# A change to a kernel

A Trainium2 kernel in raw Bass. Each change is traced through the code before it is run; then its result is given, and at the end why.

## The inputs

The reference program's inputs, by name, type and shape:

~~~text
x: float32 [32, 128, 256]
ctx_1024: float32 [32, 128, 256]
fside_BxSxS2_0: float32 [32, 128, 128]
mask_BxS2_ff1: float32 [32, 128]
L0_attn_Wq: float32 [256, 256]
L0_attn_Wk: float32 [256, 256]
L0_attn_Wv: float32 [256, 256]
L0_attn_Wo: float32 [256, 256]
L0_xattn_Wq: float32 [256, 256]
L0_xattn_bq: float32 [256]
L0_xattn_Wk: float32 [256, 256]
L0_xattn_bk: float32 [256]
L0_xattn_Wv: float32 [256, 256]
L0_xattn_bv: float32 [256]
L0_xattn_Wo: float32 [256, 256]
L0_xattn_bo: float32 [256]
L0_ffn_w_gate: float32 [1024, 256]
L0_ffn_w_up: float32 [1024, 256]
L0_ffn_w_down: float32 [256, 1024]
~~~

## The kernel

This version passes the check below. Parts that the changes do not touch are left out, as marked.

~~~python
from contextlib import ExitStack
import numpy as np
import concourse.bass as bass
from concourse import mybir
F32 = mybir.dt.float32
F32R = mybir.dt.float32r
F16 = mybir.dt.float16
BF16 = mybir.dt.bfloat16
ALU = mybir.AluOpType
ACT = mybir.ActivationFunctionType
AXX = mybir.AxisListType.X
P = 128
B, T, D = 32, 128, 256
H, DH = 16, 16
KT = D // P
INNER = 1024
IT = INNER // P
HG = 4
# ... lines 19 to 24 stand in the diff
NEG = -1e30
MAGIC = 1.5 * 2.0 ** 23
# ... lines 27 to 31 left out
class Unit:
    def __init__(self, i, u):
        self.i, self.u = i, u
    def n(self, k=0, times=1):
        return self.i * (4 * times) + (self.u + k) * times
    def half(self, k, times):
        return self.i * (2 * times) + (self.u + k) // 2 * times
    def par(self, k=0):
        return (self.u + k) % 2
    def pair_par(self, k=0):
        return (self.u + k) // 2 % 2
    def has(self, k):
        return not isinstance(self.i, int) or 0 <= 4 * self.i + self.u + k < B
# ... lines 45 to 52 left out
def at(t, n):
    return isinstance(t.i, int) and 4 * t.i + t.u == n
# ... lines 55 to 57 left out
def link(eng, ins, sem, value):
    ins.then_inc(sem, 1)
    eng.wait_ge(sem, value)
# ... lines 61 to 68 left out
        for s, part in enumerate(PART_OF_SLOT[name[0]]):
# ... lines 70 to 74 left out
def projection_block(nc, m, a):
    with ExitStack() as ctx:
        def sb(name, shape, dt):
            return ctx.enter_context(nc.sbuf_tensor(name, shape, dt))
        def sem(name):
            return ctx.enter_context(nc.semaphore(name))
        TOK = GB * T
        WEIGHTS = ("wq1", "wk2", "wk1", "wv1", "wv2")
# ... lines 83 to 89 stand in the diff
        h_split = [[sb(f"ht_{part}{j}", [P, KT, TOK], F32R) for part in ("hi", "lo")] for j in range(2)]
        k_full = sb("k_full", [P, KT, TOK], F32)
        k_split = [sb(f"k_{part}", [P, KT, TOK], F32R) for part in ("hi", "lo")]
        v_full = sb("v_full", [P, GB, D], F32)
        part = {n: [sb(f"{n}_parts{j}", [P, 2, KT, TOK], F16) for j in range(2)] for n in ("q1", "k1", "k2")}
# ... lines 95 to 100 left out
        ident_in, w_in, b_in, masks_in, const_step = sem("ident_in"), sem("w_in"), sem("b_in"), sem("masks_in"), sem("const_step")
        half_set, ones_set, w_hi, w_lo = sem("half_set"), sem("ones_set"), sem("w_hi"), sem("w_lo")
        x_in = [sem(f"x_in{j}") for j in range(2)]
        c_in = [sem(f"c_in{j}") for j in range(2)]
# ... lines 105 to 114 left out
        PASSES = ((0, 0), (0, 1), (1, 0))
# ... lines 116 to 161 left out
        def _(pe):
            def turn(i, v):
# ... lines 164 to 166 left out
                for k in range(KT):
                    for b in range(GB):
                        last = nc.tensor.transpose(m.bank[6 + k][:, b * T:(b + 1) * T],
                                                   h[:, b, k * P:(k + 1) * P], m.ident[:, :])
                    last.then_inc(t_ps, 1)
            def width_major(w, data, banks, done):
                products = [(wp, dp, k) for wp, dp in PASSES for k in range(KT)]
                for mt in range(KT):
                    for s, (wp, dp, k) in enumerate(products):
                        last = nc.tensor.matmul(m.bank[banks + mt][:, :], w_split[w][wp][:, k, mt * P:(mt + 1) * P],
                                                data[dp][:, k, :], start=(s == 0), stop=(s == len(products) - 1))
                    last.then_inc(done, 1)
            def token_major(w, data, banks, done):
                products = [(wp, dp, k) for wp, dp in PASSES for k in range(KT)]
                for b in range(GB):
                    for s, (wp, dp, k) in enumerate(products):
                        last = nc.tensor.matmul(m.bank[banks + b // 2][:, b % 2 * D:(b % 2 + 1) * D],
# ... lines 184 to 215 left out
        def _(act):
# ... lines 217 to 225 left out
            def unit(i, v, more):
# ... lines 227 to 236 left out
                for mt in range(KT):
                    act.wait_ge(k_ps, j * 2 + mt + 1)
                    nc.scalar.copy(part["k1"][v][:, 0, mt, :], m.bank[mt][:, :]).then_inc(k_hi, 1)
                act.wait_ge(k2_full, j * 2 + 2)
                for mt in range(KT):
                    nc.scalar.copy(k_split[0][:, mt, :], k_full[:, mt, :]).then_inc(kr_hi, 1)
                for c in range(2):
                    act.wait_ge(v_ps, j * 2 + c + 1)
                    nc.scalar.copy(v_self[v][:, 2 * c:2 * c + 2, :, 0, 0:DH],
                                   m.bank[4 + c][:, :].rearrange("p (b h d) -> p b h d", h=H, d=DH)).then_inc(v_hi, 1)
# ... lines 247 to 249 left out
                for c in range(2):
                    act.wait_ge(v2_full, j * 2 + c + 1)
# ... lines 252 to 268 stand in the diff
            for n in WEIGHTS[:2]:
                nc.scalar.copy(w_split[n][0][:, :, :], w_raw[n][:, :, :]).then_inc(w_hi, 1)
            turned(0, 0)
            for n in WEIGHTS[2:]:
                nc.scalar.copy(w_split[n][0][:, :, :], w_raw[n][:, :, :]).then_inc(w_hi, 1)
            act.wait_ge(b_in, 32)
            over_groups(act, unit)
            act.wait_ge(const_step, 3)
        @block.vector
        def _(dve):
# ... lines 279 to 304 left out
            def unit(i, v, more):
# ... lines 306 to 326 left out
                for c in range(2):
                    dve.wait_ge(v_hi, j * 2 + c + 1)
                    nc.vector.tensor_tensor(v_self[v][:, 2 * c:2 * c + 2, :, 1, 0:DH],
                                            m.bank[4 + c][:, :].rearrange("p (b h d) -> p b h d", h=H, d=DH),
                                            v_self[v][:, 2 * c:2 * c + 2, :, 0, 0:DH], ALU.subtract).then_inc(v_lo, 1)
                if more:
                    turned_rest(i + (v + 1) // 2, (v + 1) % 2)
                for c in range(2):
                    dve.wait_ge(v2_ps, j * 2 + c + 1)
                    wait(dve, v2_lo, j * 2)
                    nc.vector.tensor_tensor(v_full[:, 2 * c:2 * c + 2, :],
                                            m.bank[2 + c][:, :].rearrange("p (b d) -> p b d", d=D),
                                            bias_v[:, :].unsqueeze(1).to_broadcast([P, 2, D]),
                                            ALU.add).then_inc(v2_full, 1)
            for j in range(2):
# ... lines 342 to 348 stand in the diff
            norm(0, 0)
            turned_rest(0, 0)
# ... lines 351 to 353 left out
        def _(pool):
# ... lines 355 to 358 left out
            def rest(out, full, lead, of, done):
                for k in range(KT):
                    pool.wait_ge(lead, of + k + 1)
                    nc.gpsimd.tensor_tensor(out[1][:, k, :], full[:, k, :], out[0][:, k, :].bitcast(F32),
                                            ALU.subtract).then_inc(done, 1)
# ... lines 364 to 396 left out
def attention_block(nc, m, a, cross):
# ... lines 398 to 401 left out
    with ExitStack() as ctx:
        def sb(name, shape, dt):
            return ctx.enter_context(nc.sbuf_tensor(f"{tag}_{name}", shape, dt))
        def sem(name):
            return ctx.enter_context(nc.semaphore(f"{tag}_{name}"))
        s_bank, st_bank = m.bank[0:2], m.bank[2:4]
# ... lines 408 to 418 stand in the diff
        l_safe = sb("l_safe", [P, H], F32)
        l_inv = sb("l_inv", [P, H], F32)
        y = sb("y", [P, D], F32)
# ... lines 422 to 432 left out
        s_ready, max_done, nm_step, nm_ready = sem("s_ready"), sem("max_done"), sem("nm_step"), sem("nm_ready")
        mt_ps, mt_ready, st_ready, exp_done, pl_done = (
            sem("mt_ps"), sem("mt_ready"), sem("st_ready"), sem("exp_done"), sem("pl_done"))
# ... lines 436 to 441 stand in the diff
            pos_n = [sb(f"pos_n{j}", [P, T], F32R) for j in range(2)]
            pos_full = sb("pos_full", [P, T], F32)
# ... lines 444 to 452 stand in the diff
            prod_scale = [sb(f"prod_scale{j}", [P, 1], F32) for j in range(2)]
            down_scale = [sb(f"down_scale{j}", [P, 1], F32) for j in range(2)]
            row_scale = sb("row_scale", [P, 1], F32)
            h_round = sb("h_round", [P, D], F32)
# ... lines 457 to 464 left out
            ident_ready, posn_ready, post_step, post_mid, post_ready = (
                sem("ident_ready"), sem("posn_ready"), sem("post_step"), sem("post_mid"), sem("post_ready"))
            hr_ready = sem("hr_ready")
            gs_ready, gu_ps, th_done, a_step, c_done, q_step, cr_ready, cq_ready, ct_ps, ct_ready, d_ps, out_ready, out_done = (
                sem("gs_ready"), sem("gu_ps"), sem("th_done"), sem("a_step"), sem("c_done"), sem("q_step"),
                sem("cr_ready"), sem("cq_ready"), sem("ct_ps"), sem("ct_ready"), sem("d_ps"), sem("out_ready"), sem("out_done"))
        else:
            h_t = [sb(f"h_t{j}", [P, KT, 2 * T], F32) for j in range(2)]
            q_full = sb("q_full", [P, KT, 2 * T], F32)
            q_part = [sb(f"q_part{j}", [P, 2, KT, 2 * T], F16) for j in range(2)]
# ... lines 475 to 481 stand in the diff
            wo_hi, wo_lo, ones_set = sem("wo_hi"), sem("wo_lo"), sem("ones_set")
            sizes_done, sums_done, w_step = sem("sizes_done"), sem("sums_done"), sem("w_step")
# ... lines 484 to 490 stand in the diff
            ]
        block = ctx.enter_context(nc.Block())
# ... lines 493 to 542 left out
        def _(pe):
            def scores(t, k, g):
                bank, par, half = s_bank[g % 2], t.pair_par(k), t.par(k) * T
                wait(pe, max_done, t.n(k, NG) + g - 1)
                if g == 0:
                    pe.wait_ge(stack_in[par], pair_count(t, k))
                    if cross:
                        wait(pe, mt_ready, t.n(k))
                    if cross:
                        pe.wait_ge(posn_ready, t.n(k + 1))
                if cross:
                    nc.tensor.matmul(bank[:, :], ident_r[:, :], over_heads(pos_n[t.par(k)][:, :]),
                                     start=True, stop=False, skip_group_check=True)
                else:
                    nc.tensor.matmul(bank[:, :], m.ident_bf[:, :], over_heads(m.causal[:, 0, :]),
# ... lines 558 to 565 stand in the diff
                slots = 2 * SLOTS * 16
                if isinstance(t.i, int):
                    return slots * ((4 * t.i + t.u + k) // 4 + 1) + stacks_before
                return t.i * slots + slots * ((t.u + k) // 4 + 1) + stacks_before
            def turned_scores(t, g):
# ... lines 571 to 579 stand in the diff
                    nc.tensor.matmul(bank[:, :], ident_r[:, :], over_heads(pos_lo[t.par()][:, :]),
                                     start=False, stop=False, skip_group_check=True)
                else:
                    nc.tensor.matmul(bank[:, :], m.ident_bf[:, :], over_heads(m.causal[:, 1, :]),
# ... lines 584 to 599 stand in the diff
                    pe.wait_ge(v_in[t.par(k)], t.half(k, 16) + 16 + v_before)
                    wait(pe, y_ready, t.n(k))
                for j in range(HG):
                    hd = g * HG + j
# ... lines 604 to 607 left out
                    last = nc.tensor.matmul(out, p_lo[:, hd, :], vh, start=False, stop=True)
                if g == NG - 1:
                    last.then_inc(pv_done, 1)
            def turn_y(t):
# ... lines 612 to 616 left out
                for k in range(KT):
                    last = nc.tensor.transpose(w_bank[:, k * T:(k + 1) * T], y[:, k * P:(k + 1) * P], m.ident[:, :])
                last.then_inc(yt_ps, 1)
            def project(t):
                pe.wait_ge(yt_ready, t.n(0))
                if not cross and at(t, 1):
                    pe.wait_ge(wo_lo, 2)
                products = [(y_part, w_part, k) for k in range(KT)
# ... lines 625 to 635 stand in the diff
                if not cross and t.has(-3):
                    pe.wait_ge(ht_ready, t.n(-2))
                if not cross and t.u % 2 == 0 and t.has(-4):
                    pe.wait_ge(q_full_ready, t.half(-2, 1))
                if cross and t.has(-3):
                    pe.wait_ge(c_done, t.n(-2, 2))
                for k in range(KT):
                    if cross:
                        last = nc.tensor.transpose(ht_bf[:, k * T:(k + 1) * T], hq[:, k * P:(k + 1) * P], m.ident_bf[:, :])
                    else:
                        last = nc.tensor.transpose(g_bank[:, k * T:(k + 1) * T], h[:, k * P:(k + 1) * P], m.ident[:, :])
                last.then_inc(ht_ps, 1)
            def cross_queries(t):
# ... lines 649 to 651 left out
                for mt in range(KT):
                    for k in range(KT):
                        last = nc.tensor.matmul(g_bank[:, mt * 2 * T:(mt + 1) * 2 * T],
# ... lines 655 to 657 left out
            def gate_up(t, j):
# ... lines 659 to 661 left out
                for w, bank in (("gate", g_bank), ("up", u_bank)):
                    for k in range(KT):
                        last = nc.tensor.matmul(bank[:, :], hq_t[:, k, :], m.ternary[w][:, k, j * 512:(j + 1) * 512],
                                                start=(k == 0), stop=(k == KT - 1))
                last.then_inc(gu_ps, 1)
            def turn_c(t):
# ... lines 668 to 670 left out
                for j in range(IT):
                    last = nc.tensor.transpose(w_bf[:, j * T:(j + 1) * T], cq[:, j * P:(j + 1) * P], m.ident_bf[:, :])
# ... lines 673 to 676 left out
            def down(t):
# ... lines 678 to 680 left out
                else:
                    wait(pe, out_mid, t.n(-4))
                for j in range(IT):
                    last = nc.tensor.matmul(s_bank[1][:, 0:D], cq_t[:, j, :], m.ternary["down"][:, j, :],
                                            start=(j == 0), stop=(j == IT - 1))
                last.then_inc(d_ps, 1)
            def self_unit(t):
                nxt, cur, prev = t.has(1), t.has(0), t.has(-1)
                if nxt:
                    scores(t, 1, 0)
# ... lines 691 to 697 stand in the diff
                    weighted_values(t, -1, 2)
                if nxt:
                    scores(t, 1, 1)
                if cur:
# ... lines 702 to 704 left out
                if nxt:
                    scores(t, 1, 2)
# ... lines 707 to 723 stand in the diff
                    cross_queries(t)
            def cross_unit(t):
                nxt, cur, prev = t.has(1), t.has(0), t.has(-1)
                if nxt:
# ... lines 728 to 752 left out
                    gate_up(t, 1)
# ... lines 754 to 770 stand in the diff
            turn_max(first, 1)
            over_units(pe, cross_unit if cross else self_unit, DRAIN)
        @block.scalar
# ... lines 774 to 780 stand in the diff
                nc.scalar.activation(p_hi[:, g * HG:(g + 1) * HG, :], bank, ACT.Exp)
                wait(act, pl_done, t.n(0, NG) + g - 1)
                nc.scalar.activation(p_full[g % 2][:, :, :], bank, ACT.Exp).then_inc(exp_done, 1)
            def turned_rows(t):
                act.wait_ge(ht_ps, t.n(-1))
                rows = ht_bf if cross else g_bank
                half = t.par(-2) * T
                dst = hq_t[:, :, :] if cross else h_t[t.pair_par(-2)][:, :, half:half + T]
                nc.scalar.copy(dst, rows[:, 0:D].rearrange("p (k t) -> p k t", t=T)).then_inc(ht_ready, 1)
            def turned_y(t):
                act.wait_ge(yt_ps, t.n(0))
                nc.scalar.copy(yt_full[:, :, :], w_bank[:, 0:D].rearrange("p (k t) -> p k t", t=T))
                nc.scalar.copy(yt_hi[:, :, :], w_bank[:, 0:D].rearrange("p (k t) -> p k t", t=T)).then_inc(yt_mid, 1)
# ... lines 794 to 799 left out
            def output(t):
                act.wait_ge(d_ps, t.n(-3))
                wait(act, out_ready, t.n(-4))
                nc.scalar.activation(ffn_out[:, :], s_bank[1][:, 0:D], ACT.Copy,
                                     scale=down_scale[t.par(-4)][:, :]).then_inc(out_mid, 1)
# ... lines 805 to 810 left out
            def self_unit(t):
                nxt, cur, prev = t.has(1), t.has(0), t.has(-1)
# ... lines 813 to 816 left out
                if prev:
# ... lines 818 to 827 stand in the diff
                    nc.scalar.copy(q_part[t.pair_par(-3)][:, 0, :, :], q_full[:, :, :]).then_inc(q_hi, 1)
            def cross_unit(t):
                nxt, cur, prev = t.has(1), t.has(0), t.has(-1)
# ... lines 831 to 837 left out
                if t.has(-4):
                    act.wait_ge(ct_ps, t.n(-3))
                    nc.scalar.copy(cq_t[:, :, :], w_bf[:, :].rearrange("p (j t) -> p j t", t=T)).then_inc(ct_ready, 1)
# ... lines 841 to 846 left out
                if t.has(-3):
# ... lines 848 to 861 stand in the diff
                    output(t)
            def side_lead(t, k):
                act.wait_ge(post_step, t.n(k + 1))
                wait(act, st_ready, t.n(k - 1, NG))
                nc.scalar.copy(pos_hi[t.par(k)][:, :], pos_full[:, :]).then_inc(post_mid, 1)
            def stored_count(t):
                return t.i * 32 + (t.u - 3) // 4 * 32 + 32
            if cross:
                side_lead(Unit(0, -1), 1)
            else:
# ... lines 872 to 877 stand in the diff
                                  a[n].rearrange("(k p) n -> p k n", p=P)).then_inc(ffn_in, 16)
# ... lines 879 to 881 left out
                for n in ("wo1", "wo2"):
                    nc.scalar.copy(m.split[n][0][:, :, :], wo_raw[n][:, :, :]).then_inc(wo_hi, 1)
            over_units(act, cross_unit if cross else self_unit, DRAIN)
        @block.vector
        def _(dve):
            def row_max(t, k, g):
                dve.wait_ge(s_ready, t.n(k, NG) + g + 1)
                if g == 0:
                    wait(dve, nm_ready, t.n(k))
                nc.vector.tensor_reduce(neg_max[:, g * HG:(g + 1) * HG],
                                        s_bank[g % 2][:, :].rearrange("p (h t) -> p h t", t=T), AXX, ALU.max,
# ... lines 893 to 902 stand in the diff
                nc.vector.tensor_scalar(l_safe[:, :], yv[:, :, DH], 1e-9, None, ALU.max).then_inc(y_step, 1)
# ... lines 904 to 906 left out
            def normalise(t):
                dve.wait_ge(y_step, t.n(-1, 2) + 2)
                nc.vector.tensor_tensor(heads(y[:, :]), yv[:, :, 0:DH],
                                        l_inv[:, :].unsqueeze(2).to_broadcast([P, H, DH]), ALU.mult).then_inc(y_ready, 1)
            def residual(t):
# ... lines 912 to 917 stand in the diff
                    ins = nc.vector.tensor_tensor(x, w_bank[:, D:2 * D], x, ALU.add)
# ... lines 919 to 941 left out
            def product_factor(t):
                nc.vector.scalar_tensor_tensor(out=prod_scale[t.par(-2)][:, :], in0=amax[:, :], scalar=amax[:, :],
                                               in1=m.prod_col[:, :], op0=ALU.mult, op1=ALU.mult).then_inc(gs_ready, 1)
# ... lines 945 to 993 left out
            def ternary_weight(j):
# ... lines 995 to 997 left out
                link(dve, nc.vector.tensor_scalar(m.ternary[FFN[j]][:, :, :].rearrange("p k n -> p (k n)"), r, -1.0, None,
                                                  ALU.max), w_step, 8 + 3 * j)
            def mask_rows():
                dve.wait_ge(misc_in, 16 * len(misc))
                link(dve, nc.vector.tensor_scalar(m.key_neg[:, :], m.key_neg[:, :], 0.0, NEG, ALU.is_equal, ALU.mult), w_step, 15)
# ... lines 1003 to 1011 stand in the diff
                    dve.wait_ge(x_step, t.n(-2, LN) + 1)
                if nxt:
                    row_max(t, 1, 0)
                if post:
# ... lines 1016 to 1052 left out
            def cross_unit(t):
                nxt, prev, post, ffn = t.has(1), t.has(-1), t.has(-2), t.has(-3)
# ... lines 1055 to 1079 left out
                if post:
                    row_ranges(t)
                if nxt:
# ... lines 1083 to 1102 stand in the diff
                    product_factors(t)
                    down_factor(t)
                    round_product(t)
                if prev:
                    residual(t)
# ... lines 1108 to 1116 stand in the diff
            split_rest(first, 1)
            over_units(dve, cross_unit if cross else self_unit, DRAIN)
        @block.gpsimd
        def _(pool):
            def side_rows(t, k):
                par = t.par(k)
                pool.wait_ge(rawn_in[par], t.half(k, 16) + 16)
                wait(pool, s_ready, t.n(k - 1, NG))
                nc.gpsimd.tensor_tensor(pos_n[par][:, :], raw_n[par][:, :], m.key_neg[:, bass.ts(t.n(k), T)],
                                        ALU.add).then_inc(posn_ready, 1)
            def side_turned(t, k):
                pool.wait_ge(rawt_in[t.par(k)], t.half(k, 16) + 16)
                nc.gpsimd.tensor_tensor(pos_full[:, :], raw_t[t.par(k)][:, :],
                                        m.key_col[:, bass.ds(t.n(k), 1)].to_broadcast([P, T]),
                                        ALU.add).then_inc(post_step, 1)
            def side_rest(t, k):
                pool.wait_ge(post_mid, t.n(k + 1))
                nc.gpsimd.tensor_tensor(pos_lo[t.par(k)][:, :], pos_full[:, :], pos_hi[t.par(k)][:, :].bitcast(F32),
                                        ALU.subtract).then_inc(post_ready, 1)
            def turned_y_rest(t):
# ... lines 1137 to 1142 stand in the diff
                nc.gpsimd.tensor_tensor(x, x, ffn_out[:, :], ALU.add).then_inc(out_ready, 1)
            def rsqrt(t):
                pool.wait_ge(ve_ready, t.n(-1))
                nc.gpsimd.tensor_tensor(ve[:, :], mv[:, 1:2], m.eps_col[:, :], ALU.add).then_inc(pool_step, 1)
                pool.wait_ge(pool_step, t.n(-1))
                nc.gpsimd.tensor_tensor(rstd[:, :], ve[:, :], m.minus_half[:, 0:1], ALU.pow).then_inc(rs_ready, 1)
            def rests(t, g):
                pool.wait_ge(exp_done, t.n(0, NG) + g + 1)
                nc.gpsimd.tensor_tensor(p_lo[:, g * HG:(g + 1) * HG, :], p_full[g % 2][:, :, :],
                                        p_hi[:, g * HG:(g + 1) * HG, :], ALU.subtract).then_inc(pl_done, 1)
            def unit(t):
                cur = t.has(0)
# ... lines 1155 to 1164 left out
                if cur:
                    rests(t, 1)
                if t.has(-1):
# ... lines 1168 to 1173 stand in the diff
                if cross and t.has(-4):
                    output(t)
                if not cross and t.u % 2 and t.has(-3):
                    pool.wait_ge(q_hi, t.half(-1, 1))
                    nc.gpsimd.tensor_tensor(q_part[t.pair_par(-3)][:, 1, :, :], q_full[:, :, :],
                                            q_part[t.pair_par(-3)][:, 0, :, :], ALU.subtract).then_inc(q_lo, 1)
            if cross:
                first = Unit(0, -1)
                side_rows(first, 1)
                side_rows(first, 2)
                side_turned(first, 1)
# ... lines 1185 to 1190 stand in the diff
                                            ALU.subtract).then_inc(wo_lo, 1)
            over_units(pool, unit, DRAIN)
def build(nc, a):
    m = Memory()
    with ExitStack() as ctx:
        def sb(name, shape, dt):
# ... lines 1197 to 1220 stand in the diff
        attention_block(nc, m, a, cross=False)
        attention_block(nc, m, a, cross=True)
def constants():
# ... lines 1224 to 1237 stand in the diff
        "mask": mask_BxS2_ff1, "mask_t": np.asarray(mask_BxS2_ff1).T,
        "wq1": np.asarray(L0_attn_Wq).T, "wk1": np.asarray(L0_attn_Wk).T,
        "wv1": np.asarray(L0_attn_Wv).T, "wo1": np.asarray(L0_attn_Wo).T,
        "wq2": np.asarray(L0_xattn_Wq).T, "wk2": np.asarray(L0_xattn_Wk).T,
        "wv2": np.asarray(L0_xattn_Wv).T, "wo2": np.asarray(L0_xattn_Wo).T,
# ... lines 1243 to 1249 stand in the diff
    a = {n[3:]: nc.dram_tensor(n, v.shape, mybir.dt.from_np(v.dtype), kind="ExternalInput").ap() for n, v in arrays.items()}
    a["out"] = nc.dram_tensor("out_x", (B, T, D), F32, kind="ExternalOutput").ap()
# ... lines 1252 to 1254 left out
~~~

## The check

Each version is built for the chip and then run in the instruction-level simulator with its race detector on. The run must end, and the outputs must be finite and agree with the reference within bounds. A version can fail by a data race, a semaphore race, a deadlock, NaN or inf, wrong values, a read of memory that it has not written, or a refusal by the build. The simulator fills memory that was never written with NaN and refuses most reads of bytes that still belong to an earlier tile. The race detector takes semaphore waits and drains, with what follows from them, as order. Queue order serves between TensorE's matmuls and transposes, except in the row-tile case below; on another engine it does not order a compute instruction's write after an earlier compute instruction's read, whatever the distance. It also counts as data races, when nothing orders them, two engines on one PSUM bank and 32-partition quadrant, reads included; two matmuls from different row tiles of one tiling mode into one bank and quadrant; and two Pool instructions in which different Q7 cores both read or both write the same 16 partitions, the cores being counted from each operand's start partition. A wait on an engine's compute instruction covers its earlier compute instructions. Most reads of SBUF or PSUM bytes last written under another tensor's name are refused, padding included.

## Change 1, to the kernel above

~~~diff
--- before.py
+++ after.py
@@ -19,6 +19,8 @@
 NG = H // HG
 VW = DH + 1
 SLOTS = 4
+STACK = SLOTS * DH + 2
+SHIFT = 256.0
 PART_OF_SLOT = {"q": (0, 0, 1, 1), "k": (0, 1, 0, 1)}
 EPS = 1e-5
 SCALE = DH ** -0.5
@@ -83,7 +85,7 @@
         w_raw = {n: sb("raw_" + n, [P, KT, D], F32) for n in WEIGHTS}
         w_split = {n: [sb(f"{n}_{part}", [P, KT, D], F32R) for part in ("hi", "lo")] for n in WEIGHTS}
         bias_k, bias_v = sb("bias_k", [P, KT], F32), sb("bias_v", [P, D], F32)
-        consts, sel_raw = sb("consts", [P, 2 * P], F32), sb("sel_raw", [2 * H, H * P], F32)
+        consts = sb("consts", [P, 2 * P], F32)
         ctx_t = [sb(f"ctx_t{j}", [P, KT, TOK], F32) for j in range(2)]
         ctx_split = [[sb(f"ctx_{part}{j}", [P, KT, TOK], F32R) for part in ("hi", "lo")] for j in range(2)]
         h = sb("h", [P, GB, D], F32)
@@ -252,17 +254,16 @@
                     nc.scalar.copy(v_cross[v][:, 2 * c:2 * c + 2, :, 0, 0:DH],
                                    v_full[:, 2 * c:2 * c + 2, :].rearrange("p b (h d) -> p b h d", d=DH)).then_inc(v2_hi, 1)
                 if is_first(i, v):
-                    act.wait_ge(masks_in, 32)
+                    act.wait_ge(masks_in, 16)
                     nc.scalar.copy(m.ident_bf[:, :], m.ident[:, :]).then_inc(const_step, 1)
                     nc.scalar.copy(m.causal[:, :, :], consts[:, :].rearrange("p (s t) -> p s t", s=2)).then_inc(const_step, 1)
-                    nc.scalar.copy(m.head_rows[:, :, :], sel_raw[:, :].rearrange("p (h t) -> p h t", t=P)).then_inc(const_step, 1)
+                    nc.scalar.copy(m.ident_half[:, :], m.ident[:, :]).then_inc(const_step, 1)
             act.dma_start(m.ident[:, :], a["ident"]).then_inc(ident_in, 16)
             for n in WEIGHTS:
                 act.dma_start(w_raw[n][:, :, :], a[n].rearrange("(k p) n -> p k n", p=P)).then_inc(w_in, 16)
             act.dma_start(bias_k[:, :], a["bk"]).then_inc(b_in, 16)
             act.dma_start(bias_v[:, :], a["bv"].partition_broadcast(P)).then_inc(b_in, 16)
             act.dma_start(consts[:, :], a["causal"]).then_inc(masks_in, 16)
-            act.dma_start(sel_raw[:, :], a["head_rows"]).then_inc(masks_in, 16)
             act.wait_ge(ident_in, 16)
             context(0, 0)
             act.wait_ge(w_in, 16 * len(WEIGHTS))
@@ -342,7 +343,8 @@
                 for v in (v_self, v_cross):
                     nc.vector.memset(v[j][:, :, :, 1, DH], 0.0).then_inc(ones_set, 1)
                     nc.vector.memset(v[j][:, :, :, 0, DH], 1.0).then_inc(ones_set, 1)
-            dve.wait_ge(ones_set, 8)
+            nc.vector.memset(m.k_stack[0][SLOTS * DH:STACK, :, :], SHIFT).then_inc(ones_set, 1)
+            dve.wait_ge(ones_set, 9)
             dve.wait_ge(x_in[0], 16)
             row_stats(0, 0)
             moments(0, 0)
@@ -408,11 +410,11 @@
         y_bank, g_bank, u_bank, w_bank = m.bank[4:8]
         w_bf = w_bank[:, :].bitcast(BF16)
         ht_bf = u_bank[:, :].bitcast(BF16)
-        mt_bf = (s_bank[0] if cross else u_bank)[:, :].bitcast(BF16)
+        mt_half = (s_bank[0] if cross else u_bank)[:, :].bitcast(F16)
         qs, ks, v, stack_in, v_in = m.q_stack, m.k_stack, m.v, m.stack_in, m.v_in
         neg_max = sb("neg_max", [P, H], F32)
-        nm = sb("nm", [P, 2, H], BF16)
-        nm_t = [sb(f"nm_t{j}", [2 * H, T], BF16) for j in range(2)]
+        nm = sb("nm", [P, 2, H], F16)
+        nm_t = [sb(f"nm_t{j}", [2 * H, T], F16) for j in range(2)]
         p_hi = sb("p_hi", [P, H, T], F16)
         p_lo = sb("p_lo", [P, H, T], F16)
         p_full = [sb(f"p_full{j}", [P, HG, T], F32) for j in range(2)]
@@ -436,6 +438,7 @@
         pv_done, y_step, y_ready, yt_ps, yt_mid, yt_ready, wo_done = (
             sem("pv_done"), sem("y_step"), sem("y_ready"), sem("yt_ps"), sem("yt_mid"), sem("yt_ready"), sem("wo_done"))
         pool_step = sem("pool_step")
+        nm_in = [sem(f"nm_in{j}") for j in range(2)]
         x_step, ve_ready, rs_ready, h_ready, ht_ps, ht_ready = (
             sem("x_step"), sem("ve_ready"), sem("rs_ready"), sem("h_ready"), sem("ht_ps"), sem("ht_ready"))
         if cross:
@@ -444,9 +447,8 @@
             pos_hi = [sb(f"pos_hi{j}", [P, T], F32R) for j in range(2)]
             pos_lo = [sb(f"pos_lo{j}", [P, T], F32R) for j in range(2)]
             ident_r = sb("ident_r", [P, P], F32R)
-            ones_col, ones_r = sb("ones_col", [1, P], F32), sb("ones_r", [1, P], F32R)
             ffn_out = sb("ffn_out", [P, D], F32)
-            out_mid = sem("out_mid")
+            out_mid, bo_ready = sem("out_mid"), sem("bo_ready")
             amax = sb("amax", [P, 1], F32)
             act_scale = sb("act_scale", [P, 1], F32)
             gate_scale = [sb(f"gate_scale{j}", [P, 1], F32) for j in range(2)]
@@ -475,7 +477,6 @@
             q_stored = [sem(f"q_stored{j}") for j in range(2)]
             q_ps, q_full_ready, q_hi, q_lo = sem("q_ps"), sem("q_full_ready"), sem("q_hi"), sem("q_lo")
             raw = {n: sb("raw_" + n, [P, INNER * D // P], F32) for n in ("gate", "up", "down")}
-            bias_o_raw = sb("bias_o_raw", [1, D], F32)
             wo_raw = {n: sb("raw_" + n, [P, KT, D], F32) for n in ("wo1", "wo2")}
             ones, sizes, inv = sb("ones", [P, P], F32), sb("sizes", [P, 3], F32), sb("inv", [P, 3], F32)
             wo_in, misc_in, ffn_in = sem("wo_in"), sem("misc_in"), sem("ffn_in")
@@ -484,7 +485,7 @@
             misc = [
                 (m.wq2[:, :, :], a["wq2"].rearrange("(k p) n -> p k n", p=P)),
                 (m.bias_q[:, :], a["bq"]),
-                (bias_o_raw[:, :], a["bo"].unsqueeze(0)),
+                (m.bias_o[:, :], a["bo"].partition_broadcast(P)),
                 (m.key_neg[:, :], a["mask"].rearrange("b t -> (b t)").partition_broadcast(P)),
                 (m.key_col[:, :], a["mask_t"]),
                 (m.nan_col[:, :], a["mask_t"]),
@@ -558,8 +559,8 @@
                                      start=True, stop=False, skip_group_check=True)
                 for j in range(HG):
                     hd = g * HG + j
-                    last = nc.tensor.matmul(bank[:, j * T:(j + 1) * T], qs[par][:, hd, half:half + T],
-                                            ks[par][:, hd, half:half + T], start=False, stop=(j == HG - 1),
+                    last = nc.tensor.matmul(bank[:, j * T:(j + 1) * T], qs[par][0:SLOTS * DH, hd, half:half + T],
+                                            ks[par][0:SLOTS * DH, hd, half:half + T], start=False, stop=(j == HG - 1),
                                             skip_group_check=True)
                 last.then_inc(s_ready, 1)
             def pair_count(t, k):
@@ -571,9 +572,11 @@
                 bank, par, half = st_bank[g % 2], t.pair_par(), t.par() * T
                 wait(pe, exp_done, t.n(0, NG) + g - 1)
                 if g == 0:
-                    pe.wait_ge(mt_ready, t.n(1))
+                    pe.wait_ge(nm_in[t.par()], t.half(0, 32) + 32)
                     if cross:
                         pe.wait_ge(post_ready, t.n(1))
+                    if not cross and at(t, 0):
+                        pe.wait_ge(ones_set, 2)
                 if cross:
                     nc.tensor.matmul(bank[:, :], ident_r[:, :], over_heads(pos_hi[t.par()][:, :]),
                                      start=True, stop=False, skip_group_check=True)
@@ -584,16 +587,14 @@
                                      start=True, stop=False, skip_group_check=True)
                 for j in range(HG):
                     hd = g * HG + j
-                    nc.tensor.matmul(bank[:, j * T:(j + 1) * T], m.head_rows[:, hd, :], nm_t[t.par()][:, :],
-                                     start=False, stop=False, skip_group_check=True)
                     last = nc.tensor.matmul(bank[:, j * T:(j + 1) * T], ks[par][:, hd, half:half + T],
                                             qs[par][:, hd, half:half + T], start=False, stop=(j == HG - 1),
                                             skip_group_check=True)
                 last.then_inc(st_ready, 1)
             def turn_max(t, k):
                 pe.wait_ge(nm_ready, t.n(k + 1))
-                nc.tensor.transpose(mt_bf[0:2 * H, 0:T], nm[:, :, :].rearrange("p s h -> p (s h)"),
-                                    m.ident_bf[:, :]).then_inc(mt_ps, 1)
+                nc.tensor.transpose(mt_half[0:2 * H, 0:T], nm[:, :, :].rearrange("p s h -> p (s h)"),
+                                    m.ident_half[:, :]).then_inc(mt_ps, 1)
             def weighted_values(t, k, g):
                 pe.wait_ge(pl_done, t.n(k, NG) + g + 1)
                 if g == 0:
@@ -625,11 +626,7 @@
                             for y_part, w_part in ((yt_hi, 0), (yt_hi, 1), (yt_lo, 0))]
                 for j, (y_part, w_part, k) in enumerate(products):
                     last = nc.tensor.matmul(w_bank[:, D:2 * D], y_part[:, k, :], m.split[wo][w_part][:, k, :],
-                                            start=(j == 0), stop=(not cross and j == len(products) - 1))
-                if cross:
-                    for part in range(2):
-                        last = nc.tensor.matmul(w_bank[:, D:2 * D], ones_r[:, :], m.bias_o[part][:, :],
-                                                start=False, stop=(part == 1))
+                                            start=(j == 0), stop=(j == len(products) - 1))
                 last.then_inc(wo_done, 1)
             def turn_h(t):
                 pe.wait_ge(h_ready, t.n(-1))
@@ -691,7 +688,6 @@
                 if cur:
                     turned_scores(t, 0)
                 if at(t, SUMS_UNIT):
-                    pe.wait_ge(ones_set, 1)
                     pe.wait_ge(sizes_done, 3)
                     nc.tensor.matmul(u_bank[:, 0:3], ones[:, :], sizes[:, :], start=True, stop=True).then_inc(sums_done, 1)
                 if prev:
@@ -707,17 +703,18 @@
                 if cur:
                     turned_scores(t, 2)
                     weighted_values(t, 0, 0)
+                if nxt:
+                    scores(t, 1, 3)
                 if prev:
                     turn_y(t)
-                if nxt:
-                    scores(t, 1, 3)
                 if t.has(-2):
                     turn_h(t)
                 if cur:
                     turned_scores(t, 3)
+                if nxt:
+                    turn_max(t, 1)
+                if cur:
                     weighted_values(t, 0, 1)
-                if nxt:
-                    turn_max(t, 1)
                 if prev:
                     project(t)
                 if t.u % 2 and t.has(-3):
@@ -754,17 +751,18 @@
                 if cur:
                     turned_scores(t, 2)
                     weighted_values(t, 0, 1)
+                if nxt:
+                    turn_max(t, 1)
+                if cur:
                     turned_scores(t, 3)
                 if prev:
                     project(t)
-                if nxt:
-                    turn_max(t, 1)
                 if t.has(-2):
                     turn_h(t)
                 if t.has(-4):
                     down(t)
             if cross:
-                pe.wait_ge(ident_ready, 3)
+                pe.wait_ge(ident_ready, 1)
             first = Unit(0, -1)
             for g in range(NG):
                 scores(first, 1, g)
@@ -774,7 +772,13 @@
         def _(act):
             def maxima(t, k):
                 act.wait_ge(mt_ps, t.n(k + 1))
-                nc.scalar.copy(nm_t[t.par(k)][:, :], mt_bf[0:2 * H, 0:T]).then_inc(mt_ready, 1)
+                nc.scalar.copy(nm_t[t.par(k)][:, :], mt_half[0:2 * H, 0:T]).then_inc(mt_ready, 1)
+            def stack_maxima(t, k):
+                act.wait_ge(mt_ready, t.n(k + 1))
+                half = t.par(k) * T
+                for s in range(2):
+                    act.dma_start(qs[t.pair_par(k)][SLOTS * DH + s:SLOTS * DH + s + 1, :, half:half + T],
+                                  nm_t[t.par(k)][s * H:(s + 1) * H, :]).then_inc(nm_in[t.par(k)], 16)
             def exps(t, g):
                 act.wait_ge(st_ready, t.n(0, NG) + g + 1)
                 bank = st_bank[g % 2][:, :].rearrange("p (h t) -> p h t", t=T)
@@ -818,10 +822,12 @@
                     turned_y(t)
                 if t.has(-2):
                     turned_rows(t)
+                if nxt:
+                    maxima(t, 1)
                 if cur:
                     exps(t, 3)
                 if nxt:
-                    maxima(t, 1)
+                    stack_maxima(t, 1)
                 if t.u % 2 and t.has(-3):
                     act.wait_ge(q_full_ready, t.half(-1, 1))
                     act.wait_ge(q_stored[t.pair_par(-3)], stored_count(t))
@@ -848,14 +854,16 @@
                     gate_tanh(t, 1)
                 if t.has(-2):
                     scaled_rows(t)
+                if nxt:
+                    maxima(t, 1)
                 if cur:
                     exps(t, 2)
+                if nxt:
+                    stack_maxima(t, 1)
                 if t.has(-2):
                     rounded_rows(t)
                 if cur:
                     exps(t, 3)
-                if nxt:
-                    maxima(t, 1)
                 if t.has(-2):
                     turned_rows(t)
                 if t.has(-4):
@@ -872,6 +880,7 @@
                 for n in ("wo1", "wo2"):
                     act.dma_start(wo_raw[n][:, :, :], a[n].rearrange("(k p) n -> p k n", p=P)).then_inc(wo_in, 16)
             maxima(Unit(0, -1), 1)
+            stack_maxima(Unit(0, -1), 1)
             if not cross:
                 for n in ("gate", "up", "down"):
                     act.dma_start(raw[n][:, :].rearrange("p (k n) -> p k n", n=a[n].shape[1]),
@@ -893,10 +902,11 @@
                                         negate=True).then_inc(max_done, 1)
             def split_max(t, k):
                 dve.wait_ge(max_done, t.n(k + 1, NG))
-                nc.vector.tensor_copy(nm[:, 0, :], neg_max[:, :]).then_inc(nm_step, 1)
+                nc.vector.tensor_scalar(nm[:, 0, :], neg_max[:, :], 1 / SHIFT, None, ALU.mult).then_inc(nm_step, 1)
             def split_rest(t, k):
                 dve.wait_ge(nm_step, t.n(k + 1))
-                nc.vector.tensor_tensor(nm[:, 1, :], neg_max[:, :], nm[:, 0, :], ALU.subtract).then_inc(nm_ready, 1)
+                nc.vector.scalar_tensor_tensor(out=nm[:, 1, :], in0=neg_max[:, :], scalar=1 / SHIFT, in1=nm[:, 0, :],
+                                               op0=ALU.mult, op1=ALU.subtract).then_inc(nm_ready, 1)
             yv = y_bank[:, 0:H * VW].rearrange("p (h d) -> p h d", d=VW)
             def row_sums(t):
                 dve.wait_ge(pv_done, t.n(0))
@@ -912,6 +922,7 @@
                 x = m.x[:, t.n(-1), :]
                 dve.wait_ge(wo_done, t.n(0))
                 if cross:
+                    dve.wait_ge(bo_ready, t.n(0))
                     ins = nc.vector.scalar_tensor_tensor(out=x, in0=w_bank[:, D:2 * D], scalar=m.nan_col[:, bass.ds(t.n(-1), 1)],
                                                          in1=x, op0=ALU.add, op1=ALU.add)
                 else:
@@ -1003,9 +1014,6 @@
                 link(dve, nc.vector.tensor_scalar(m.key_col[:, :], m.key_col[:, :], 0.0, NEG, ALU.is_equal, ALU.mult), w_step, 16)
                 link(dve, nc.vector.tensor_scalar(m.nan_col[:, :], m.nan_col[:, :], 0.0, 3e38, ALU.is_equal, ALU.mult), w_step, 17)
                 link(dve, nc.vector.tensor_scalar(m.nan_col[:, :], m.nan_col[:, :], 3e38, 0.0, ALU.mult, ALU.mult), w_step, 18)
-                link(dve, nc.vector.tensor_copy(m.bias_o[0][:, :], bias_o_raw[:, :]), w_step, 19)
-                link(dve, nc.vector.tensor_tensor(m.bias_o[1][:, :], bias_o_raw[:, :], m.bias_o[0][:, :].bitcast(F32),
-                                                  ALU.subtract), w_step, 20)
             def self_unit(t):
                 nxt, prev, post = t.has(1), t.has(-1), t.has(-2)
                 if post:
@@ -1083,20 +1091,20 @@
                     row_max(t, 1, 3)
                 if post:
                     row_inverse(t)
+                if nxt:
+                    split_max(t, 1)
+                if post:
                     gate_factor(t)
                 if nxt:
-                    split_max(t, 1)
+                    split_rest(t, 1)
                 if post:
                     row_scales(t)
                 if ffn:
                     gated(t, 1)
-                if nxt:
-                    split_rest(t, 1)
+                if post:
+                    product_factor(t)
                 if ffn:
                     product(t, 1)
-                if post:
-                    product_factor(t)
-                if ffn:
                     product_size(t)
                     product_range(t)
                     product_inverse(t)
@@ -1108,9 +1116,6 @@
             first = Unit(0, -1)
             if cross:
                 nc.vector.tensor_copy(ident_r[:, :], m.ident[:, :]).then_inc(ident_ready, 1)
-                nc.vector.memset(ones_col[:, :], 1.0).then_inc(ident_ready, 1)
-                dve.wait_ge(ident_ready, 2)
-                nc.vector.tensor_copy(ones_r[:, :], ones_col[:, :]).then_inc(ident_ready, 1)
             for g in range(NG):
                 row_max(first, 1, g)
             split_max(first, 1)
@@ -1137,6 +1142,8 @@
                 pool.wait_ge(yt_mid, t.n(0))
                 nc.gpsimd.tensor_tensor(yt_lo[:, :, :], yt_full[:, :, :], yt_hi[:, :, :].bitcast(F32),
                                         ALU.subtract).then_inc(yt_ready, 1)
+            def add_bias(b):
+                nc.gpsimd.tensor_tensor(m.x[:, b, :], m.x[:, b, :], m.bias_o[:, :], ALU.add).then_inc(bo_ready, 1)
             def output(t):
                 x = m.x[:, t.n(-4), :]
                 pool.wait_ge(out_mid, t.n(-3))
@@ -1168,6 +1175,8 @@
                     turned_y_rest(t)
                 if cross and t.has(1):
                     side_rest(t, 1)
+                if cross and cur:
+                    add_bias(t.n(0))
                 if cur:
                     rests(t, 2)
                     rests(t, 3)
@@ -1185,6 +1194,8 @@
                 side_rest(first, 1)
             else:
                 nc.gpsimd.memset(ones[:, :], 1.0).then_inc(ones_set, 1)
+                pool.wait_ge(ones_set, 1)
+                nc.gpsimd.memset(m.k_stack[1][SLOTS * DH:STACK, :, :], SHIFT).then_inc(ones_set, 1)
                 for j, n in enumerate(("wo1", "wo2")):
                     pool.wait_ge(wo_hi, j + 1)
                     nc.gpsimd.tensor_tensor(m.split[n][1][:, :, :], wo_raw[n][:, :, :], m.split[n][0][:, :, :].bitcast(F32),
@@ -1197,24 +1208,23 @@
             return ctx.enter_context(nc.sbuf_tensor(name, shape, dt))
         m.bank = [ctx.enter_context(nc.psum_tensor(f"bank{j}", [P, 512], F32)) for j in range(8)]
         m.x = sb("x", [P, B, D], F32)
-        m.ident, m.ident_bf = sb("ident", [P, P], F32), sb("ident_bf", [P, P], BF16)
+        m.ident, m.ident_bf, m.ident_half = sb("ident", [P, P], F32), sb("ident_bf", [P, P], BF16), sb("ident_half", [P, P], F16)
         m.causal = sb("causal", [P, 2, T], BF16)
-        m.head_rows = sb("head_rows", [2 * H, H, P], BF16)
         m.minus_half, m.eps_col = sb("minus_half", [P, GB], F32), sb("eps_col", [P, 1], F32)
         m.scratch = {n: nc.dram_tensor("parts_" + n, (2, D, B * T), F16).ap() for n in ("q1", "k1", "q2", "k2")}
         m.scratch |= {n: nc.dram_tensor("parts_" + n, (B, T, H * 2 * VW), F16).ap() for n in ("v1", "v2")}
-        m.q_stack, m.k_stack = [sb("q_stack0", [SLOTS * DH, H, 2 * T], F16)], [sb("k_stack0", [SLOTS * DH, H, 2 * T], F16)]
+        m.q_stack, m.k_stack = [sb("q_stack0", [STACK, H, 2 * T], F16)], [sb("k_stack0", [STACK, H, 2 * T], F16)]
         m.v = [sb(f"v{j}", [P, H, 2, VW], F16) for j in range(2)]
         m.stack_in, m.v_in, m.rawn_in, m.rawt_in = (
             [ctx.enter_context(nc.semaphore(f"{n}{j}")) for j in range(2)] for n in ("stack_in", "v_in", "rawn_in", "rawt_in"))
         projection_block(nc, m, a)
-        m.q_stack.append(sb("q_stack1", [SLOTS * DH, H, 2 * T], F16))
-        m.k_stack.append(sb("k_stack1", [SLOTS * DH, H, 2 * T], F16))
+        m.q_stack.append(sb("q_stack1", [STACK, H, 2 * T], F16))
+        m.k_stack.append(sb("k_stack1", [STACK, H, 2 * T], F16))
         m.raw_n, m.raw_t = ([sb(f"{n}{j}", [P, T], F32) for j in range(2)] for n in ("raw_n", "raw_t"))
         m.wq2 = sb("wq2", [P, KT, D], F32)
         m.split = {n: [sb(f"{n}_{part}", [P, KT, D], F32R) for part in ("hi", "lo")] for n in ("wo1", "wo2")}
         m.ternary = {n: sb("t_" + n, [P, a[n].shape[0] // P, a[n].shape[1]], BF16) for n in ("gate", "up", "down")}
-        m.bias_q, m.bias_o = sb("bias_q", [P, KT], F32), [sb(f"bo_{part}", [1, D], F32R) for part in ("hi", "lo")]
+        m.bias_q, m.bias_o = sb("bias_q", [P, KT], F32), sb("bias_o", [P, D], F32)
         m.key_neg, m.key_col, m.nan_col = sb("key_neg", [P, B * T], F32), sb("key_col", [P, B], F32), sb("nan_col", [P, B], F32)
         m.mean_size = sb("mean_size", [P, 3], F32)
         m.gate_col, m.prod_col, m.down_col = (sb(n, [P, 1], F32) for n in ("gate_col", "prod_col", "down_col"))
@@ -1224,14 +1234,13 @@
     row, col = np.arange(P)[:, None], np.arange(P)[None, :]
     ident = (row == col).astype(np.float32)
     causal = np.concatenate([NEG * (col > row), NEG * (row > col)], axis=1).astype(np.float32)
-    head_rows = (np.arange(2 * H)[:, None] % H == np.arange(H)[None, :]).astype(np.float32)
-    return ident, causal, np.repeat(head_rows, P, axis=1)
+    return ident, causal
 def kernel(x, ctx_1024, fside_BxSxS2_0, mask_BxS2_ff1, L0_attn_Wq, L0_attn_Wk, L0_attn_Wv, L0_attn_Wo,
            L0_xattn_Wq, L0_xattn_bq, L0_xattn_Wk, L0_xattn_bk, L0_xattn_Wv, L0_xattn_bv, L0_xattn_Wo, L0_xattn_bo,
            L0_ffn_w_gate, L0_ffn_w_up, L0_ffn_w_down):
     import concourse.bacc as bacc
     from concourse.bass_utils import run_bass_kernel_spmd
-    ident, causal, head_rows = constants()
+    ident, causal = constants()
     arrays = {
         "x": x, "ctx_t": np.asarray(ctx_1024).reshape(B * T, D).T,
         "side": fside_BxSxS2_0, "side_t": np.asarray(fside_BxSxS2_0).transpose(0, 2, 1),
@@ -1243,7 +1252,7 @@
         "bq": np.asarray(L0_xattn_bq).reshape(KT, P).T, "bk": np.asarray(L0_xattn_bk).reshape(KT, P).T,
          "bv": L0_xattn_bv, "bo": L0_xattn_bo,
         "gate": np.asarray(L0_ffn_w_gate).T, "up": np.asarray(L0_ffn_w_up).T, "down": np.asarray(L0_ffn_w_down).T,
-        "ident": ident, "causal": causal, "head_rows": head_rows,
+        "ident": ident, "causal": causal,
     }
     arrays = {f"in_{n}": np.ascontiguousarray(v) for n, v in arrays.items()}
     nc = bacc.Bacc("TRN2", target_bir_lowering=False, num_devices=1)
~~~

### Trace

1. Hunks in order.
- `STACK` = 66, `SHIFT` = 256.
- Projection: `sel_raw` and its DMA go, the `masks_in` wait becomes 16, and ACT writes `m.ident_half` in place of `head_rows`. DVE sets `k_stack[0][64:66]` and waits `ones_set` 9.
- Attention buffers: `mt_half`, `nm` and `nm_t` become F16, `nm_in[0..1]` and `bo_ready` are new, and `ones_col`, `ones_r` and `bias_o_raw` go. `m.bias_o` [P, D] is loaded by the `misc` DMA.
- PE: `scores` reads rows 0:64. `turned_scores` reads all 66 rows, waits `nm_in` instead of `mt_ready`, and waits `ones_set` 2 at unit 0. The `head_rows` and bias matmuls go, `turn_max` moves earlier in both units, and `ident_ready` is awaited at 1.
- ACT: `stack_maxima` DMAs `nm_t` into `qs[...][64+s]`, and `maxima` moves ahead of an `exps` call.
- DVE: the maxima are scaled by 1/256, `residual` waits `bo_ready`, two `w_step` links go, and the cross order changes.
- Pool: `add_bias` updates `m.x[:, b, :]`, and a memset fills `k_stack[1][64:66]`.
- Build: the stacks grow to 66 partitions.

2. Projection counts. One DMA is left on `masks_in`, so 16 is its full count. `const_step` still gets three increments for `wait_ge(const_step, 3)`. `ones_set` gets 2·2·2 + 1 = 9. The memset starts at partition 64 and covers 2 partitions, on DVE and on Pool, where core 4 owns partitions 64 to 79. The stack loads fill rows 0:64, disjoint from it. Bytes per partition of the stacks are unchanged at 16·256·2 = 8192.

3. Arithmetic. Rows 64 and 65 of `ks` hold 256, and those of `qs` hold the hi and lo parts of `neg_max`/256 per head and query. The 66-row contraction adds 256·(hi+lo) = `neg_max` to each query column, which the removed matmul supplied. A fully masked row would give 1e30/256, which is inf in F16. The causal diagonal is never masked, and the cross mask is input data that the code does not fix.

4. `nm_in` counts. Unit n adds 32 to `nm_in[n%2]`. `t.half(0, 32) + 32` gives 32 for n=0 and n=1, 64 for n=2, and 7·64+32+32 = 512 for n=31, which is 16 units × 32. Could the DMAs of n+2 fill the count early? `stack_maxima` for n+2 needs `mt_ready` ≥ n+3, hence `turn_max` for n+2, which PE issues in unit n+1, after its `nm_in` wait in unit n. The waits always fall on full counts.

5. Overwrite of `qs` rows 64:66. The DMA for unit n writes parity (n//2)%2, half n%2, last read by `turned_scores` of unit n−4. The chain `mt_ps` → `mt_ready` ≥ n+1 comes from a transpose issued in PE unit n−1, later than those matmuls, so the write is covered. `scores` no longer touches those rows.

6. Overwrite of `nm_t[par]`. The DMAs for unit n read it, and `maxima` for n+2 rewrites it after `mt_ps` ≥ n+3. That transpose is issued after PE passed `nm_in` for unit n, which marks both DMAs complete. `act.wait_ge(mt_ready, t.n(k + 1))` orders the DMA after ACT's copy.

7. The DMA shape. The destination is one partition with [1, 16, 128] elements, and the source is 16 partitions × 128. Both hold 2048 F16 values with head outermost, each SBUF side takes partitions from dim 0 only, and there is no cast on the ACT queue.

8. Does the bank of `mt_half` collide after the dropped `mt_ready` wait? In cross it is `s_bank[0]`. `scores(t, 1, 0)` keeps `wait(pe, mt_ready, t.n(k))`. The transpose waits `nm_ready`, which follows `max_done` for all four groups, so DVE has finished the bank. In self it is `u_bank`: the transpose for n+1 follows `nm_in` for n, which follows ACT's copy for n through `mt_ready`. The sums matmul into `u_bank[:, 0:3]` comes after `turned_scores(t, 0)`, so ACT's copy is done by then. The DVE read of the sums is left out.

9. Deadlock from the reorderings? Self, PE order: `turned_scores(3)`, `turn_max`, `weighted_values(0,1)`, `project`. ACT runs `turned_y`, `turned_rows`, `maxima`, `exps(3)`. `maxima` needs `turn_max`, whose own wait is for DVE's `split_rest`, after `scores(t,1,3)`, and PE needs no `exps(3)` before it. Cross: PE issues `turned_scores(2)`, `weighted_values(0,1)`, `turn_max`, and ACT does `maxima` before `exps(2)`. `weighted_values(0,1)` needs `pl_done` of group 1 only, and `turned_scores(2)` needs `exp_done` of group 0. `turned_scores(3)` needs group 1. No printed cycle appears. The DVE self order, lines 1016 to 1052, is left out.

10. `ones` and `k_stack[1]`. Pool increments `ones_set` to 1, waits for it, and then increments it to 2. PE waits for 2 at unit 0, which is a static unit under `at`. This precedes the first read of `ks[1]` at unit 2 and the sums matmul, so the removed wait at 1 is covered.

11. `add_bias`, same-batch accesses. Pool unit n reads and writes `m.x[:, n, :]`. DVE `residual` in unit n+1 uses `x[n]` and waits `bo_ready` ≥ n+1, and batches 0..n give exactly n+1 increments. For n=31 the wait is 32 of 32. Does anything in the cross block touch `x[n]` between the block start and `add_bias`? The residual comes in unit n+1, the norm in unit n+2 and `output` in unit n+4, all later. The self-block writes, and the `misc` DMA of `bias_o` awaited in `mask_rows` by `misc_in`, lie in the previous block. The cross code reads `m.key_neg` across that same boundary.

12. Could Pool stall DVE? `add_bias` has no wait of its own. It sits behind `turned_y_rest(t)` of unit n, whose `yt_mid` wait belongs to batch n−1, a full unit before the residual needs it. Its Pool neighbours `side_rest` and `rests` touch other tensors, and all three operands start at partition 0, so each Q7 core stays on its own 16 partitions.

13. DVE cross reorder. `split_max` then `split_rest` keep their `max_done` and `nm_step` waits. `split_max` overwrites `nm`, read by the previous transpose, and `max_done` comes from `s_ready` of later PE work. `product_factor` now precedes `product(t, 1)`. It writes `prod_scale[t.par(-2)]`, while the batch of `product` is n−3 with the other parity. The bodies of `product` and `row_scales` are left out. The removed `w_step` 19 and 20 were the last printed links. A later wait on them would lie in omitted lines.

14. Space. `ident_half` adds 256 bytes per partition, `head_rows` frees 4096, `sel_raw` frees 8192, and `bias_o` drops from 2048 to 1024. The total shrinks.

15. Weighing. No printed line yields a certain fault. The possible ones rest on omitted lines or data: an unordered DVE pair after the cross reorder, a cycle through DVE's self order, or F16 overflow on a fully masked row. The riskiest new access is the DMA into `qs[...][64:66]`. It is closed on the read side by `pe.wait_ge(nm_in[t.par()], t.half(0, 32) + 32)` and on the write side by `act.wait_ge(mt_ready, t.n(k + 1))`. The version is expected to pass.

Verdict before the run: it passes the check (chance of passing: 62 in 100).

### Result

The version failed with a data race.

~~~text
RaceCondition: Serialization hazard (Pool instruction with Q7 core 0 writing SBUF partitions 64-79 then Pool instruction with Q7 core 4 writing SBUF partitions 64-79): the earlier instruction is Pool instruction #86 and engine Pool is only synchronized with Pool instructions through #85 when the current instruction issues; two Q7 cores both reading, or both writing, the same 16 SBUF partitions at the same time can corrupt data and hang the Pool engine (seen on trn2 hardware). Make the Pool engine wait for the earlier instruction's completion before it issues the current one.
Earlier instruction:
I-4417 :  PL Memset wait:S[s_ones_set]>=1 out=[dt.float16@k_stack1_set+262144:[[4096, 2], [1, 4096]]] mode=Const constant=23552  update:S[s_ones_set]++1
Current instruction:
I-4419 :  PL TensorTensor wait:S[s_wo_hi]>=1 out=[dt.float32r@wo1_lo_set:[[512, 128], [1, 512]]] in=[dt.float32@s_raw_wo1_set:[[512, 128], [1, 512]], dt.float32@wo1_hi_set:[[512, 128], [1, 512]]] op=AluOpType.subtract  update:S[s_wo_lo]++1
~~~

## Trying a fix

The message pairs two Pool writes on partitions 64-79: #86, the new memset of `m.k_stack[1][SLOTS * DH:STACK, :, :]`, and the subtraction into `m.split["wo1"][1]`. Q7 cores are counted from each operand's start partition. The memset starts at 64, so core 0 serves it, not core 4 as step 2 says. The subtraction starts at 0, so core 4 serves its partitions 64-79. The printed `pool.wait_ge(ones_set, 1)` covers only the earlier memset of `ones`, and `wo_hi` counts ACT's copies. Pool is therefore synchronized only through #85, while #86 may still run. The repair has to make Pool wait for #86, whose increment takes `ones_set` to 2. Directly after the memset, one wait serves both subtractions and all later Pool work. No other printed Pool instruction starts off partition 0.

~~~diff
--- before.py
+++ after.py
@@ -1197,4 +1197,5 @@
                 pool.wait_ge(ones_set, 1)
                 nc.gpsimd.memset(m.k_stack[1][SLOTS * DH:STACK, :, :], SHIFT).then_inc(ones_set, 1)
+                pool.wait_ge(ones_set, 2)
                 for j, n in enumerate(("wo1", "wo2")):
                     pool.wait_ge(wo_hi, j + 1)
~~~

Only the two Pool memsets raise this block's `ones_set` in printed lines, so the count reaches 2 and the new wait cannot hang. It orders the memset before every later Pool instruction, and PE's wait for 2 is unchanged. No buffer is added. The remaining risk is a fault that the early stop hid, such as one in the reordered cross unit or in the `nm_in` DMAs; the trace found none there. Chance of passing: 87 in 100.

The patched version passed the check.

The run confirms the cause and the patch, in the check's simulator only; the patched version was not run on a chip. The added wait cures the fault by ordering the memset before the subtraction. It gives up only the overlap of those two instructions and keeps the whole change. The same wait after `pool.wait_ge(wo_hi, j + 1)` would serve as well. The F16 range for a fully masked row stays open.

## Why change 1 failed

The check's statement decides the case: Q7 cores are counted from each operand's start partition, and two unordered Pool instructions may not write the same 16 partitions from different cores, even in different tensors. Before the change the subtraction followed only the memset of `ones`, which also starts at partition 0, so the cores matched.

The message says such overlap can corrupt data and hang the Pool engine, and that this was seen on trn2 hardware. The Trainium skill's "GPSIMD Engine Reference" states that consecutive Pool instructions are no barrier between Q7 cores. On a chip, harm from this kernel is not shown, since it was not run there.

The trace in hindsight. Step 2 went wrong with "on Pool, where core 4 owns partitions 64 to 79". It took a fixed mapping, while the check counts cores from the operand's start partition.

Step 10 traced `ones_set` to PE's wait at 2 and never looked at the Pool instruction after the memset. The hunk prints it: the `("wo1", "wo2")` loop. Step 12 applied the start-partition test, "all three operands start at partition 0", to `add_bias` and its neighbours alone. The same test on the memset would have shown the race, so step 15's "No printed line yields a certain fault" was false.

Step 10 was also loose in placing the first read of `ks[1]` at unit 2: `scores(t, 1, g)` already reads its rows 0:64 in unit 1, and only rows 64:66 are first read at unit 2. That leaves its conclusion on PE's wait intact.

The counts of steps 4 and 14 (512; 256, 4096, 8192, 2048 to 1024) hold on recount. The patched version keeps the reordered DVE code and the F16 maxima, so step 15's other suspicions did not fail the check.

To carry over. When a change adds or moves a Pool instruction, or removes a wait between two of them, count the Q7 cores from the start partition of each operand and compare them with those of the Pool instructions before and after it, whatever tensors they touch. Where different cores would both read, or both write, the same 16 partitions, check that a wait that covers the earlier instruction's completion, or an explicit Pool drain, stands between the two.
